# A change to a kernel

A Trainium2 kernel in raw Bass for eight cores. Each change is traced through the code before it is run; then its result is given, and at the end why.

## The inputs

From the reference program:

~~~python
kernel_name = 'mk_xattn_ffn_d4_seqx_r8_1b7636'
~~~

The reference program's inputs, by name, type and shape, before any split over the cores:

~~~text
x: float32 [8, 128, 128]
ctx_1024: float32 [8, 128, 128]
L0_xattn_in_proj_w: float32 [384, 128]
L0_xattn_in_proj_b: float32 [384]
L0_xattn_out_w: float32 [128, 128]
L0_xattn_out_b: float32 [128]
L0_ffn_ln_gamma: float32 [128]
L0_ffn_ln_beta: float32 [128]
L0_ffn_abel_w: float32 [128, 128]
L0_ffn_abel_b: float32 [128]
L0_ffn_moe_gate_w: float32 [128, 8]
L0_ffn_moe_gate_b: float32 [8]
L0_ffn_ew1: float32 [8, 128, 256]
L0_ffn_eb1: float32 [8, 256]
L0_ffn_ew2: float32 [8, 256, 128]
L0_ffn_eb2: float32 [8, 128]
L0_ffn_gens: float32 [3, 128, 128]
L0_ffn_gc_w: float32 [256, 1]
L0_ffn_gc_b: float32 [1]
L1_xattn_Wq: float32 [128, 128]
L1_xattn_bq: float32 [128]
L1_xattn_Wk: float32 [128, 128]
L1_xattn_bk: float32 [128]
L1_xattn_Wv: float32 [128, 128]
L1_xattn_bv: float32 [128]
L1_xattn_Wo: float32 [128, 128]
L1_xattn_bo: float32 [128]
L1_xattn_w1: float32 [64, 3]
L1_xattn_b1: float32 [64]
L1_xattn_w2: float32 [64, 64]
L1_xattn_b2: float32 [64]
L1_xattn_w3: float32 [1, 64]
L1_xattn_b3: float32 [1]
L1_ffn_w1: float32 [8, 512, 128]
L1_ffn_w2: float32 [8, 128, 256]
L1_ffn_router_w: float32 [8, 128]
L2_xattn_Wq: float32 [128, 128]
L2_xattn_Wk: float32 [128, 128]
L2_xattn_Wv: float32 [128, 128]
L2_xattn_Wo: float32 [128, 128]
L2_ffn_w_gate: float32 [512, 128]
L2_ffn_w_up: float32 [512, 128]
L2_ffn_w_down: float32 [128, 512]
L3_xattn_Wq: float32 [128, 512]
L3_xattn_Wkv: float32 [128, 1024]
L3_xattn_null_kv: float32 [2, 64]
L3_xattn_ln_q_g: float32 [512]
L3_xattn_ln_q_b: float32 [512]
L3_xattn_ln_out_g: float32 [512]
L3_xattn_ln_out_b: float32 [512]
L3_xattn_Wout: float32 [512, 128]
L3_ffn_gate_w: float32 [128, 8]
L3_ffn_gate_b: float32 [8]
L3_ffn_w1: float32 [8, 128, 512]
L3_ffn_b1: float32 [8, 512]
L3_ffn_w2: float32 [8, 512, 128]
L3_ffn_b2: float32 [8, 128]
~~~

## The kernel

This version passes the check below. Parts that the changes do not touch are left out, as marked.

~~~python
import concourse.bass as bass
from concourse import mybir
from contextlib import ExitStack
CORES = 8
T, D = 128, 128
NH, HD = 16, 8
GR, HG = 4, 4
E = 8
EPS = 1e-5
NEG = -1.0e30
LOG_T_MIN, LOG_T_MAX = -2.302585092994046, 2.302585092994046
LN2 = 0.6931471805599453
LOG_SCALE = -1.5 * LN2
MAGIC = 1.5 * 2.0 ** 23
LH, LD = 8, 64
INNER = LH * LD
BLOCKS = INNER // 128
SQUARINGS = 4
ROOT = 177.0 ** 0.5
X3 = 2.0 / 3.0
X1, X2 = X3 * (1 + ROOT) / 88, X3 * (1 + ROOT) / 352
X4, X5 = (-271 + 29 * ROOT) / (315 * X3), 11 * (-1 + ROOT) / (1260 * X3)
X6, X7 = 11 * (-9 + ROOT) / (5040 * X3), (89 - ROOT) / (5040 * X3 ** 2)
Y2 = (857 - 58 * ROOT) / 630
CONST_COLS = dict(ident=128, iota8=8, mask4=4, ind16=16, causal_q=128, causal_k=128)
PARAM_COLS = dict(
    l0_wq=128, l0_wk=128, l0_wv=128, l0_bq=1, l0_bk=1, l0_bv=1,
    l0_wo=128, ln_gamma=1, ln_beta=1, abel_w=128, l0_gate=8, l0_gate_b=8, l0_b2=128, gc_a=128, gc_m=128, gc_b=1,
# ... lines 29 to 33 left out
LOADS = [("l0_wq", "l0_bv"), ("l0_wo", "gc_b"), ("l1_wq", "l1_gate"), ("l2_wq", "null_v"), ("l2_wg", "l2_wd"),
         ("l3_wq", "l3_b2")]
ROW_COLS = dict(l0_bo=128, l1_bo=128, abel_b=128)
MOE_W = [(256, 256, 2), (512, 256, 0), (512, 512, 4)]
EXPERTS_PER_LOAD = 2
def places(cols):
    at, out = 0, {}
    for name, width in cols.items():
        out[name] = (at, width)
        at += width
    return out, at
CONST_AT, CONST_N = places(CONST_COLS)
PARAM_AT, PARAM_N = places(PARAM_COLS)
ROW_AT, ROW_N = places(ROW_COLS)
def build(nc, x_in, ctx_in, gens_in, consts_in, params_in, rows_in, moe0_in, moe1_in, moe2_in, out):
    fp32, bf16, u32 = mybir.dt.float32, mybir.dt.bfloat16, mybir.dt.uint32
    ALU, ACT, AX = mybir.AluOpType, mybir.ActivationFunctionType, mybir.AxisListType
    moe_in = [moe0_in, moe1_in, moe2_in]
    HG_SCALE = HD ** -0.5
    ctx = ExitStack()
    with ctx:
        def sb(name, shape, dt=fp32):
            return ctx.enter_context(nc.sbuf_tensor(name, shape, dt))
        def sem(name):
            return ctx.enter_context(nc.semaphore(name))
# ... lines 59 to 66 left out
        assert E * sum(MOE_W[0]) == E // 2 * sum(MOE_W[2])
        def experts_of(tile, m):
            return tile[:].rearrange("p (e n) -> p e n", n=sum(MOE_W[m]))
        def expert(m, e):
            if m == 2 and e >= E // 2:
                return experts_of(moe0, 2)[:, e - E // 2]
            return experts_of([moe0, moe1, moe2][m], m)[:, e]
        early = sb("early", [128, 7, 2 * 3 * D])
        gen, gen2, lift, mid, high, scaled, pw = [early[:, k].rearrange("p (a g n) -> p a g n", a=2, g=3) for k in range(7)]
        pws = [pw, lift]
        late = early[:].rearrange("p k n -> p (k n)")
        def const(name):
            at, n = CONST_AT[name]
            return consts[:, at:at + n]
        def par(name, lo=0, n=None):
            at, width = PARAM_AT[name]
            return params[:, at + lo:at + (width if n is None else lo + n)]
        def row(name, lo=0, n=None):
            at, width = ROW_AT[name]
            return rows[:, at + lo:at + (width if n is None else lo + n)]
        ident = const("ident")
        identb = sb("identb", [128, 128], bf16)
        causq = sb("causq", [128, T], bf16)
        causk = sb("causk", [128, T], bf16)
        ones = sb("ones", [128, 128])
        log_gain = sb("log_gain", [128, 1])
        bn = sb("bn", [T, 6])
        mv = sb("mv", [T, 8, 2])
        veps = sb("veps", [T, 9])
        rstd = sb("rstd", [T, 9])
        neghalf = sb("neghalf", [128, 1])
        xn = sb("xn", [T, 8, D])
        xnT = sb("xnT", [D, 8, T])
        kT = sb("kT", [D, 3, T])
        V = sb("V", [T, 3, D])
        Km = sb("Km", [D, HG * T])
        qT = sb("qT", [D, 2, T])
        rstd_row = sb("rstd_row", [D, T])
        qscaled = sb("qscaled", [D, T])
        Vz = sb("Vz", [T, NH * 128 + 128])
        def head_columns(half, first):
            at = half * 8 * 128 + first
            return Vz[:, at:at + 8 * (128 + HD)].rearrange("p (h s) -> p h s", s=128 + HD)[:, :, 0:HD]
        negmb = sb("negmb", [T, 2, NH], bf16)
        Ex = sb("Ex", [T, NH * T])
        rinv = sb("rinv", [D, T])
        oT = sb("oT", [D, 3, T])
        F = sb("F", [128, 3, NH])
        qsum = sb("qsum", [D, 1])
        ksum = sb("ksum", [D, 1])
        negF = sb("negF", [T, NH])
        w1f = sb("w1f", [128, 3, 64])
        bqs = sb("bqs", [D, 1])
        zsum = sb("zsum", [T, 2, NH])
        zrec = sb("zrec", [T, 3, NH])
        tmlp = sb("tmlp", [64, 2, NH])
        logt = sb("logt", [128, NH])
        tinv = sb("tinv", [128, NH])
        lg = sb("lg", [T, 3, E])
        pr = sb("pr", [T, E])
        mx = sb("mx", [T, 3, 8])
# ... lines 128 to 133 left out
        RING = 4
# ... lines 135 to 177 left out
        bank = [ctx.enter_context(nc.psum_tensor(f"bank{i}", [128, 512], fp32)) for i in range(8)]
# ... lines 179 to 183 left out
        ones_made, vz_made, caus_made, bd_made, ident_made, gamma_made, gwo_made = [sem(n) for n in (
            "ones_made", "vz_made", "caus_made", "bd_made", "ident_made", "gamma_made", "gwo_made")]
# ... lines 186 to 189 left out
        q_ps, q_ready, s_ps, max_ready, st_ps, exp_ready, av_done, oT_ready, out_ps = [
            sem(n) for n in ("q_ps", "q_ready", "s_ps", "max_ready", "st_ps", "exp_ready", "av_done",
                             "oT_ready", "out_ps")]
        vz_ready, tanh_gate = sem("vz_ready"), sem("tanh_gate")
# ... lines 194 to 198 left out
        high_summed, low_summed = sem("high_summed"), sem("low_summed")
        head_exp_ready, rstd_ps, rstd_row_ready, q_scaled = [sem(n) for n in (
            "head_exp_ready", "rstd_ps", "rstd_row_ready", "q_scaled")]
        centred_ready, late_ready = sem("centred_ready"), sem("late_ready")
        wgt_ready, wT_ps, wT_ready, bias_ps = [sem(n) for n in ("wgt_ready", "wT_ps", "wT_ready", "bias_ps")]
# ... lines 204 to 218 left out
        lno_ps, lno_ready, q3_ps, qs_ready, qe_ready, qeT_ps, qeT_ready, o3_ps, o3_ready, o3T_ps, o3T_ready, y3_ps = [sem(n) for n in (
            "lno_ps", "lno_ready", "q3_ps", "qs_ready", "qe_ready", "qeT_ps", "qeT_ready", "o3_ps", "o3_ready", "o3T_ps", "o3T_ready", "y3_ps")]
        block = ctx.enter_context(nc.Block())
        HALVES = [slice(0, INNER // 2), slice(INNER // 2, INNER)]
        HEAD_HALVES = [slice(0, LH // 2), slice(LH // 2, LH)]
        QET_BANKS, O3_BANKS, O3T_BANKS = [1, 0], [2, 4], [3, 1]
        SCALED = 2.0 ** -SQUARINGS
        FOURTH = X2 * SCALED ** 4
        idt6 = ident.unsqueeze(1).broadcast_to([128, 6, 128])
        def flat(a):
            return a.rearrange("p a g n -> p (a g) n")
        TURN = {0: 1, 1: 2, 2: 3, 3: 4, 4: 5, 6: 6, 7: 7}
        CHUNKS = [w2 // 128 for _, w2, _ in MOE_W]
        S_BANKS = [[0, 1, 2, 5], [0, 1, 2, 3], [0, 1, 2, 3]]
        UP_RING = [[0, 1], [0, 1, 5, 3], [0, 1, 2, 3]]
        DOWN_BANKS = [[2, 3, 2, 3, 2, 3, 2, 7], [6, 7, 2], [6, 7]]
        up_at = lambda m, e: bank[UP_RING[m][e % len(UP_RING[m])]]
        down_at = lambda m, e: bank[DOWN_BANKS[m][e % len(DOWN_BANKS[m])]][:, 0:D]
        AV_BANKS = [[2, 5], [2, 3], [1, 2]]
        av_at = lambda K, half: bank[AV_BANKS[K][half]][:, 0:T]
        OUT_BANKS = [3, 5, 5]
        out_of = lambda K: bank[OUT_BANKS[K]][:, 0:D]
        ST_BANKS = [[3, 4, 0, 1], [7, 5, 4, 0], [6, 7, 5, 4]]
        RSTD_BANKS = {2: 0, 3: 6, 4: 5, 7: 6}
        RSTD_ROWS = {2: 1, 3: 2, 4: 3, 7: 4}
        LAG = [2, 3, 2]
        LATE = 6
        @block.sync
        def _(sp):
            def load_params(n):
                first, last = LOADS[n]
                lo, hi = PARAM_AT[first][0], sum(PARAM_AT[last])
                sp.dma_start(params[:, lo:hi], params_in[:, lo:hi]).then_inc(params_loaded[n], 16)
            def load_experts(m):
                for i in range(E // EXPERTS_PER_LOAD):
                    e = slice(EXPERTS_PER_LOAD * i, EXPERTS_PER_LOAD * (i + 1))
                    place, to = experts_of([moe0, moe1, moe2][m], m), e
                    if m == 2 and i >= E // EXPERTS_PER_LOAD // 2:
                        sp.wait_ge(down_ps[0], E)
                        place, to = experts_of(moe0, 2), slice(e.start - E // 2, e.stop - E // 2)
                    sp.dma_start(place[:, to, :], moe_in[m][:, e, :]).then_inc(moe_loaded[m][i], 16)
            sp.dma_start(x[:], x_in).then_inc(x_loaded, 16)
# ... lines 261 to 276 left out
            sp.dma_start(out, x[:]).then_inc(stored, 16)
            sp.wait_ge(stored, 16)
        @block.gpsimd
        def _(pool):
            steps = [0]
            def link(ins):
                steps[0] += 1
                ins.then_inc(pchain, 1)
                pool.wait_ge(pchain, steps[0])
            def deviation(n):
                pool.wait_ge(veps_ready, n + 1 if n < 6 else n)
                nc.gpsimd.tensor_tensor(rstd[:, n:n + 1], veps[:, n:n + 1], neghalf[:], ALU.pow).then_inc(rstd_ready, 1)
            def deviation3(k):
                pool.wait_ge(ve3_ready, k + 1)
                nc.gpsimd.tensor_tensor(rs3[:, k:k + 1], ve3[:, k:k + 1], neghalf[:], ALU.pow).then_inc(rs3_ready, 1)
            nc.gpsimd.memset(ones[:], 1.0).then_inc(ones_made, 1)
            nc.gpsimd.memset(neghalf[:], -0.5).then_inc(neghalf_made, 1)
            nc.gpsimd.memset(log_gain[:], -LN2 - LOG_SCALE).then_inc(ones_made, 1)
            nc.gpsimd.memset(Vz[:], 0.0).then_inc(vz_made, 1)
            pool.wait_ge(vz_made, 1)
            for half in range(2):
                nc.gpsimd.memset(head_columns(half, 64 * (1 - half)), 1.0).then_inc(vz_made, 1)
            def value_columns(K):
                pool.wait_ge(v_ready, K + 1)
                if K:
                    pool.wait_ge(av_done, 2 * K)
                for half in range(2):
                    last = nc.gpsimd.tensor_copy(head_columns(half, 64 * half),
                                                 V[:, K, 64 * half:64 * half + 64].rearrange("p (h d) -> p h d", d=HD))
                last.then_inc(vz_ready, 1)
            def head_keys(K):
                pool.wait_ge(k_ready, K + 1)
                pool.wait_ge(st_ps, GR * K)
                in_group(Km[:], kT[:, K]).then_inc(km_ready, 1)
            def in_group(dst, src):
                return nc.gpsimd.tensor_tensor(dst.rearrange("p (s t) -> p s t", s=HG), src.unsqueeze(1).broadcast_to([D, HG, T]),
                                               const("mask4").unsqueeze(2).broadcast_to([D, HG, T]), ALU.mult)
            def weight_quant(k):
                w = par(("l2_wg", "l2_wu", "l2_wd")[k])
                link(nc.gpsimd.tensor_scalar(wr[:, 0], w, wsc[:, 1, k:k + 1], MAGIC, ALU.mult, ALU.add))
                link(nc.gpsimd.tensor_scalar(wr[:, 1], wr[:, 0], MAGIC, 1.0, ALU.subtract, ALU.min))
                nc.gpsimd.tensor_scalar(wq[:, k, :], wr[:, 1], -1.0, None, ALU.max).then_inc(wq_ready, 1)
                pool.wait_ge(wq_ready, k + 1)
            pool.wait_ge(neghalf_made, 1)
            deviation(0)
            pool.wait_ge(consts_loaded, 16)
            pool.wait_ge(gens_loaded, 16)
            link(nc.gpsimd.tensor_scalar(flat(scaled), flat(gen), X5 / X4 * SCALED, 0.0, ALU.mult, ALU.add))
            link(nc.gpsimd.tensor_tensor(flat(high), flat(scaled), idt6, ALU.add))
            value_columns(0)
            pool.wait_ge(gen2_ready, 2)
            link(nc.gpsimd.tensor_scalar(flat(scaled), flat(gen2), X6 / X4 * SCALED ** 2, 0.0, ALU.mult, ALU.add))
            link(nc.gpsimd.tensor_tensor(flat(high), flat(scaled), flat(high), ALU.add))
            nc.gpsimd.tensor_scalar(flat(scaled), flat(gen), SCALED, 0.0, ALU.mult, ALU.add).then_inc(high_summed, 1)
            pool.wait_ge(high_summed, 1)
            link(nc.gpsimd.tensor_tensor(flat(pw), flat(scaled), idt6, ALU.add))
            link(nc.gpsimd.tensor_scalar(flat(scaled), flat(gen2), Y2 * SCALED ** 2, 0.0, ALU.mult, ALU.add))
            nc.gpsimd.tensor_tensor(flat(pw), flat(scaled), flat(pw), ALU.add).then_inc(low_summed, 1)
            pool.wait_ge(params_loaded[1], 16)
            nc.gpsimd.tensor_scalar(gammac[:], par("ln_gamma"), (1.0 + EPS) ** -0.5, None, ALU.mult).then_inc(gamma_made, 1)
            deviation(1)
            pool.wait_ge(mv_ready, 1)
            pool.wait_ge(x_ready, 1)
            link(nc.gpsimd.tensor_tensor(rstd[:, 8:9], veps[:, 8:9], neghalf[:], ALU.pow))
            link(nc.gpsimd.tensor_scalar(xres[:, 0], x[:], mv[:, 1, 0:1], rstd[:, 8:9], ALU.subtract, ALU.mult))
            link(nc.gpsimd.tensor_tensor(xres[:, 1], xres[:, 0], x[:], ALU.add))
            value_columns(1)
            pool.wait_ge(abel_ready, 1)
            nc.gpsimd.tensor_scalar(abel[:, 1], abel[:, 0], 0.5, None, ALU.mult).then_inc(xres_ready, 1)
            pool.wait_ge(xres_ready, 1)
            nc.gpsimd.tensor_tensor(xres[:, 2], xres[:, 1], abel[:, 1], ALU.add).then_inc(xres_ready, 1)
            pool.wait_ge(masks_loaded, 16)
            nc.gpsimd.tensor_copy(causq[:], const("causal_q"))
            nc.gpsimd.tensor_copy(causk[:], const("causal_k")).then_inc(caus_made, 1)
            head_keys(1)
            pool.wait_ge(params_loaded[2], 16)
            for a, gain in enumerate((1.0 / (T * T), -1.0 / T, 1.0 / ((T - 1) * T))):
                nc.gpsimd.tensor_scalar(w1f[:, a], par("t_w1", 64 * a, 64), gain, None, ALU.mult).then_inc(w1_made, 1)
            nc.gpsimd.tensor_scalar(bqs[:], par("l1_bq"), HG_SCALE, None, ALU.mult).then_inc(w1_made, 1)
            deviation(2)
            pool.wait_ge(sq_ready, SQUARINGS + 2)
            nc.gpsimd.memset(Bd, 0.0).then_inc(bd_made, 1)
            pool.wait_ge(null_ready, 1)
            nc.gpsimd.tensor_tensor(nullpart, km[:, 3].unsqueeze(2).broadcast_to([128, BLOCKS, LD]),
                                    par("null_v").unsqueeze(1).broadcast_to([128, BLOCKS, LD]), ALU.mult).then_inc(null_made, 1)
# ... lines 362 to 364 left out
            deviation(4)
            pool.wait_ge(q_ready, 3)
            pool.wait_ge(wsc_ready, 1)
            weight_quant(0)
            weight_quant(1)
            deviation(5)
            weight_quant(2)
            pool.wait_ge(params_loaded[5], 16)
            nc.gpsimd.tensor_tensor(gwo, par("l3_wo").rearrange("p (j d) -> p j d", j=BLOCKS),
                                    par("lno_g").unsqueeze(2).broadcast_to([128, BLOCKS, D]), ALU.mult).then_inc(gwo_made, 1)
# ... lines 375 to 378 left out
        def _(act):
            copy = lambda dst, src: nc.scalar.activation(dst, src, ACT.Copy)
            def norm_turned(n):
                act.wait_ge(xnT_ps, TURN[n])
                src = bank[4][:, xnT_at]
                if n in (3, 7):
                    copy(rstd_row[:], src).then_inc(centred_ready, 1)
                else:
                    copy(xnT[:, n], src).then_inc(xnT_ready, 1)
# ... lines 388 to 402 left out
            def values_copied(K, ps):
                copy(V[:, K], bank[ps][:, 128:256]).then_inc(v_ready, 1)
            def attention(K):
# ... lines 406 to 415 left out
                if K == 1:
# ... lines 417 to 421 left out
                    linear_keys()
                    for r in range(GR):
                        act.wait_ge(negF_ready, r + 1)
                        for h in range(HG * r, HG * (r + 1)):
                            if h == NH - 2:
                                last.then_inc(stat_half, 1)
                            last = nc.scalar.activation(Ein[:, T * h:T * (h + 1)],
                                                        bank[S_BANKS[1][r]][:, T * (h % HG):T * (h % HG + 1)],
                                                        ACT.Exp, bias=negF[:, h:h + 1],
                                                        accum_out=zsum[:, 0, h:h + 1])
                        last.then_inc(stat_ready, 1)
                    act.preload_act_table(ACT.Gelu)
                    for k in range(2):
                        act.wait_ge(mlp_ps, k + 1)
                        nc.scalar.activation(tmlp[:, k, :], bank[2][0:64, NH * k:NH * (k + 1)], ACT.Gelu,
                                             bias=par(f"t_b{k + 1}")[0:64]).then_inc(mlp_ready, 1)
                    act.preload_act_table(ACT.Exp)
                    act.wait_ge(logt_ready, 1)
                    act.wait_ge(ones_made, 2)
                    act.wait_ge(st_ps, 2 * GR)
                    nc.scalar.activation(tinv[:], logt[:], ACT.Exp, scale=-1.0, bias=log_gain[:]).then_inc(tinv_ready, 1)
                    act.wait_ge(tinv_ready, 1)
                    for h in range(HG):
                        nc.scalar.activation(Ex[:, T * h:T * (h + 1)], bank[ST_BANKS[1][0]][:, T * h:T * (h + 1)], ACT.Exp,
                                             scale=tinv[:, h:h + 1]).then_inc(head_exp_ready, 1)
                    for r in range(1, GR):
                        cols = slice(HG * T * r, HG * T * (r + 1))
                        act.wait_ge(ein_ready, r)
                        last = nc.scalar.activation(Ex[:, cols], Ein[:, cols], ACT.Exp)
                        last.then_inc(exp_ready, 2 if r == 1 else 1)
                else:
                    if K == 0:
                        nc.scalar.activation(qT[:, 0], src, ACT.Identity, bias=par("l0_bq")).then_inc(q_ready, 1)
                        values_copied(0, 3)
                        for a in range(2):
                            act.wait_ge(gen_ps, a + 1)
                            copy(gen2[:, a], bank[6 + a][:, 0:384].rearrange("p (g n) -> p g n", g=3)).then_inc(gen2_ready, 1)
                    for r in range(GR):
                        act.wait_ge(st_ps, GR * K + r + 1)
                        if K and r == 0:
                            act.wait_ge(av_done, 2 * K)
                        nc.scalar.activation(Ex[:, HG * T * r:HG * T * (r + 1)], bank[ST_BANKS[K][r]][:], ACT.Exp,
                                             scale=HG_SCALE).then_inc(exp_ready, 1)
                    if K == 0:
                        act.preload_act_table(ACT.Gelu)
            def squared_half(k, a):
                act.wait_ge(sq_ps, 2 * k + a + 1)
                return copy(pws[(k + 1) % 2][:, a], bank[6 + a][:, 0:384].rearrange("p (g n) -> p g n", g=3))
            def linear_keys():
                act.wait_ge(kmax_ready, 3)
                for j in range(BLOCKS):
                    nc.scalar.activation(EkT[:, j], bank[6][:, T * j:T * (j + 1)], ACT.Exp, bias=km[:, 1, j:j + 1],
                                         accum_out=km[:, 2, j:j + 1])
                nc.scalar.activation(km[:, 3], km[:, 0], ACT.Exp).then_inc(ekT_ready, 1)
            def experts(m):
                if m:
                    norm_turned([1, 3, 7][m])
                def router():
                    act.wait_ge(gap_ready, m + 1)
                    if m == 1:
                        nc.scalar.activation(pr[:], lg[:, 1], ACT.Exp, bias=sm[:, 1, 0:1],
                                             accum_out=sm[:, 1, 1:2]).then_inc(gap_done, 1)
                    else:
                        nc.scalar.activation(sm[:, m, 1:2], sm[:, m, 0:1], ACT.Tanh, scale=0.5).then_inc(gap_done, 1)
# ... lines 486 to 489 left out
                for e in range(E):
                    if m != 1 and e == 3:
                        act.wait_ge(wT_ps, 1 if m == 0 else 2)
                        if m == 0:
# ... lines 494 to 523 left out
            def bit_ffn():
                act.preload_act_table(ACT.Silu)
                act.wait_ge(gu_ps, 1)
                act.wait_ge(asc_ready, 1)
                for c in HALVES:
                    nc.scalar.activation(hgate[:, c], bank[0][:, c], ACT.Silu, scale=asc[:, 4:5]).then_inc(gate_ready, 1)
                act.preload_act_table(ACT.Exp)
# ... lines 531 to 559 left out
        def _(dve):
            steps = [0]
            def link(ins):
                steps[0] += 1
                ins.then_inc(dchain, 1)
                dve.wait_ge(dchain, steps[0])
            def signal(ins):
                steps[0] += 1
                ins.then_inc(dchain, 1)
                return steps[0]
# ... lines 570 to 597 left out
            def series_fourth():
                dve.wait_ge(gens_loaded, 16)
                dve.wait_ge(gen2_ready, 2)
                nc.vector.scalar_tensor_tensor(flat(lift), flat(gen), X1 / (X2 * SCALED), flat(gen2), ALU.mult,
                                               ALU.add).then_inc(lift_ready, 1)
            def halves(ps):
                return [(a, bank[ps + a][:, 0:384].rearrange("p (g n) -> p g n", g=3)) for a in range(2)]
            def series_eighth():
                dve.wait_ge(gen_ps, 3)
                dve.wait_ge(high_summed, 1)
                for a, fourth in halves(6):
                    nc.vector.scalar_tensor_tensor(mid[:, a], gen2[:, a], X3 * SCALED ** 2 / FOURTH, fourth, ALU.mult, ALU.add)
                    last = nc.vector.scalar_tensor_tensor(high[:, a], fourth, X7 / X4 * FOURTH, high[:, a], ALU.mult, ALU.add)
                last.then_inc(mid_ready, 1)
            def series_sum(a):
                dve.wait_ge(gen_ps, 4 + a)
                dve.wait_ge(low_summed, 1)
                nc.vector.scalar_tensor_tensor(pw[:, a], bank[6 + a][:, 0:384].rearrange("p (g n) -> p g n", g=3), X4 * FOURTH,
                                               pw[:, a], ALU.mult, ALU.add).then_inc(pw_ready, 1)
# ... lines 617 to 629 left out
            def rotation_step(k):
                dve.wait_ge(sq_ps, 2 * SQUARINGS + k)
                nc.vector.tensor_copy([rot23, rot][k][:, 0:D], bank[6][:, 0:128]).then_inc(sq_ready, 1)
                if k == 1:
                    dve.wait_ge(sq_ready, SQUARINGS + 2)
                    nc.vector.scalar_tensor_tensor(gjunk[:, 1], rot[:, 0:D], 1.0, par("gc_m"), ALU.mult, ALU.mult,
                                                   accum_out=rot[:, D:D + 1]).then_inc(sq_ready, 1)
            def attention(K):
# ... lines 638 to 647 left out
                    dve.wait_ge(rstd_row_ready, K)
                    dve.wait_ge(q_ps, K + 1)
                    if K == 1:
                        nc.vector.scalar_tensor_tensor(qscaled[:], bank[4][:, q_at], HG_SCALE, rstd_row[:], ALU.mult,
                                                       ALU.mult).then_inc(q_scaled, 1)
                    else:
                        nc.vector.tensor_tensor(qT[:, 1], bank[4][:, q_at], rstd_row[:], ALU.mult).then_inc(q_ready, 1)
                if K == 1:
                    linear_key_shift()
                    statistics()
                else:
                    for r in range(GR):
                        dve.wait_ge(s_ps, GR * K + r + 1)
                        nc.vector.tensor_reduce(negmb[:, K // 2, HG * r:HG * (r + 1)],
                                                bank[S_BANKS[K][r]][:].rearrange("p (s t) -> p s t", s=HG), AX.X, ALU.max,
                                                negate=True).then_inc(max_ready, 1)
                if K == 0:
                    series_fourth()
                for half in range(2):
                    dve.wait_ge(av_done, 2 * K + half + 1)
                    mine, other = slice(64 * half, 64 * half + 64), slice(64 - 64 * half, 128 - 64 * half)
                    link(nc.vector.reciprocal(rinv[mine], av_at(K, half)[other]))
                    last = nc.vector.tensor_tensor(oT[mine, K], av_at(K, half)[mine], rinv[mine], ALU.mult)
                    if K == 0 and half == 0:
                        series_eighth()
                last.then_inc(oT_ready, 1)
                if K == 0:
                    series_sum(0)
                dve.wait_ge(out_ps, K + 1)
            def residual(K):
                sums[0] += 1
                nc.vector.tensor_copy(x[:], out_of(K)).then_inc(x_ready, 1)
            def link_x(ins):
                sums[0] += 1
                ins.then_inc(x_ready, 1)
                dve.wait_ge(x_ready, sums[0])
            sums = [0]
            def masked_keys():
                dve.wait_ge(params_loaded[0], 16)
                dve.wait_ge(k_ready, 1)
                nc.vector.tensor_tensor(Km[:].rearrange("p (s t) -> p s t", s=HG), kT[:, 0].unsqueeze(1).broadcast_to([D, HG, T]),
                                        mask, ALU.mult).then_inc(km_ready, 1)
            def statistics():
                def squares(first, end):
                    dve.wait_ge(stat_half, 1) if end == NH - 2 else dve.wait_ge(stat_ready, (end - 1) // HG + 1)
                    for h in range(first, end):
                        e = Ein[:, T * h:T * (h + 1)]
                        last = nc.vector.scalar_tensor_tensor(Ex[:, T * h:T * (h + 1)], e, 1.0, e, ALU.mult, ALU.mult,
                                                              accum_out=zsum[:, 1, h:h + 1])
                    return last
                dve.wait_ge(q_ready, 2)
                dve.wait_ge(k_ready, 2)
                nc.vector.tensor_scalar(F[:, 0], const("ind16"), qsum[:], ksum[:], ALU.mult, ALU.mult).then_inc(feat_ready, 1)
                def maxima(r):
                    dve.wait_ge(s_ps, GR + r + 1)
                    nc.vector.tensor_reduce(negF[:, HG * r:HG * (r + 1)], bank[S_BANKS[1][r]][:].rearrange("p (s t) -> p s t", t=T),
                                            AX.X, ALU.max, negate=True).then_inc(negF_ready, 1)
                maxima(0)
                maxima(1)
                maxima(2)
                squares(0, HG)
                maxima(3)
                squares(HG, 2 * HG)
                squares(2 * HG, 3 * HG)
                squares(NH - HG, NH - 2)
                dve.wait_ge(stat_ready, GR)
                inverse = signal(nc.vector.reciprocal(zrec[:, 0], zsum[:, 0]))
                squares(NH - 2, NH - 1)
# ... lines 716 to 726 left out
                for r in range(1, GR):
                    dve.wait_ge(st_ps, GR + r + 1)
                    nc.vector.tensor_tensor(Ein[:, HG * T * r:HG * T * (r + 1)].rearrange("p (s t) -> p s t", s=HG),
                                            bank[ST_BANKS[1][r]][:].rearrange("p (s t) -> p s t", s=HG),
# ... lines 731 to 733 left out
            def linear_key_maxima():
                dve.wait_ge(kT3_ps, 1)
                dve.wait_ge(params_loaded[3], 16)
                nc.vector.tensor_reduce(km[:, 0], bank[6][:].rearrange("p (j t) -> p j t", j=BLOCKS), AX.X,
                                        ALU.max).then_inc(kmax_ready, 1)
            def linear_key_shift():
                dve.wait_ge(kmax_ready, 1)
                link(nc.vector.tensor_tensor(km[:, 0], km[:, 0], par("null_k"), ALU.max))
                nc.vector.tensor_scalar(km[:, 1], km[:, 0], -1.0, None, ALU.mult).then_inc(kmax_ready, 1)
                dve.wait_ge(kmax_ready, 2)
                nc.vector.tensor_tensor(km[:, 0], par("null_k"), km[:, 1], ALU.add).then_inc(kmax_ready, 1)
            def linear_sums():
                dve.wait_ge(ekT_ready, 1)
                link(nc.vector.tensor_tensor(km[:, 2], km[:, 2], km[:, 3], ALU.add))
                link(nc.vector.reciprocal(km[:, 4], km[:, 2]))
                nc.vector.tensor_scalar(km[:, 4], km[:, 4], 8.0, None, ALU.mult).then_inc(null_ready, 1)
# ... lines 750 to 835 left out
            def gated_first(t):
                src = up_at(1, t)
                dve.wait_ge(tanh_gate, t + 1)
                if t >= RING:
                    dve.wait_ge(down_ps[1], t - RING + 1)
                gates[t] = signal(nc.vector.scalar_tensor_tensor(hg[:, t % RING], hg[:, t % RING], 1.0, src[:, 0:256], ALU.add,
                                                                 ALU.mult))
            def gated(t):
                dve.wait_ge(dchain, gates[t])
                nc.vector.tensor_tensor(hs[:, t % RING, 0:256], up_at(1, t)[:, 256:512], hg[:, t % RING], ALU.mult)\
                    .then_inc(h_ready[1], 1)
            gates = {}
            def gate_scores(m):
                dve.wait_ge(lg_ps, m + 1)
                src = bank[4][:, lg_at]
                s = sm[:, m]
                if m == 1:
                    link(nc.vector.tensor_copy(lg[:, 1], src))
                    nc.vector.tensor_reduce(s[:, 0:1], lg[:, 1], AX.X, ALU.max, negate=True).then_inc(gap_ready, 1)
                else:
                    link(nc.vector.tensor_tensor(lg[:, m], src, par("l0_gate_b" if m == 0 else "l3_gate_b"), ALU.add))
                    link(nc.vector.max(mx[:, m], lg[:, m]))
                    nc.vector.tensor_tensor(s[:, 0:1], mx[:, m, 1:2], mx[:, m, 0:1], ALU.subtract).then_inc(gap_ready, 1)
            def top_softmax(m, first, second):
                weights, inverse, total = lg[:, m], sm[:, m, 2:3], sm[:, m, 1:2]
                dve.wait_ge(gap_done, m + 1)
                inverted = signal(nc.vector.reciprocal(inverse, total))
                first()
                dve.wait_ge(dchain, inverted)
                halved = signal(nc.vector.tensor_scalar(weights, pr[:], inverse, 0.5, ALU.mult, ALU.mult))
                second()
                dve.wait_ge(dchain, halved)
                link(nc.vector.max(mx[:, m], weights))
            def gate_weights(m, first=None, second=None):
                s = sm[:, m]
                found = signal(nc.vector.max_index(ix[:, m], mx[:, m], lg[:, m]))
# ... lines 872 to 888 left out
            def wgt_step(ins, m):
                ins.then_inc(wgt_ready, 1)
                dve.wait_ge(wgt_ready, m + 1)
            def weight_scales():
                dve.wait_ge(wtot_ps, 1)
                link(nc.vector.tensor_scalar(wsc[:, 0], bank[4][:, 0:3], 1.0 / (D * 512), 1e-5, ALU.mult, ALU.max))
                nc.vector.reciprocal(wsc[:, 1], wsc[:, 0]).then_inc(wsc_ready, 1)
            def quant_scales(sc, guard):
                link(nc.vector.tensor_scalar(sc[:, 1:2], sc[:, 0:1], guard, 1.0 / 127.0, ALU.max, ALU.mult))
                link(nc.vector.reciprocal(sc[:, 2:3], sc[:, 1:2]))
# ... lines 899 to 986 left out
        def _(pe):
            mm = nc.tensor.matmul
            def keys_values(K, ps):
                wk, wv = par(f"l{K}_wk"), par(f"l{K}_wv")
                if K == 0:
                    pe.wait_ge(ctx_loaded, 16)
                    pe.wait_ge(params_loaded[0], 16)
                mm(bank[ps][:, 0:128], wk, ctxT[:], start=True, stop=True)
                mm(bank[ps][:, 128:256], ctxT[:], wv, start=True, stop=True).then_inc(kv_ps, 1)
            def turn_norm(n):
                pe.wait_ge(xn_ready, n + 1)
                nc.tensor.transpose(bank[4][:, xnT_at], xn[:, n], ident).then_inc(xnT_ps, 1)
            def scale_row(n):
                pe.wait_ge(rstd_ready, n + 1 if n < 6 else n)
                mm(bank[RSTD_BANKS[n]][:, 0:T], rstd[:, n:n + 1].broadcast_to([T, D]), ident, start=True,
                   stop=True).then_inc(rstd_ps, 1)
            def attention(K):
# ... lines 1004 to 1020 left out
                def scores(r):
                    rr = slice(32 * r, 32 * r + 32)
                    dst = bank[S_BANKS[K][r]]
                    mm(dst[:], qT[rr, K // 2], Km[rr], start=K < 2, stop=True).then_inc(s_ps, 1)
                def scores_turned(*groups):
                    for s in range(HG):
                        cols = slice(T * s, T * (s + 1))
                        for r in groups:
                            rr = slice(32 * r, 32 * r + 32)
                            mm(bank[ST_BANKS[K][r]][:, cols], Km[rr, cols], qT[rr, K // 2], start=K < 2 and s == 0,
                               stop=True, skip_group_check=True)
                def less_maxima(r):
                    if K == 1:
                        pe.wait_ge(negF_ready, r + 1)
                    else:
                        pe.wait_ge(max_ready, GR * (K // 2) + r + 1)
                    dst = bank[ST_BANKS[K][r]]
                    for s in range(HG):
                        h = HG * r + s
                        shift, unit = (negF[:, h:h + 1], ident) if K == 1 else (negmb[:, K // 2, h:h + 1], identb[:])
                        last = mm(dst[:, T * s:T * (s + 1)], shift.broadcast_to([T, T]), unit,
                                  start=False, stop=True, skip_group_check=True)
                    last.then_inc(st_ps, 1)
                def values(r):
                    if r == 0:
                        pe.wait_ge(vz_ready, K + 1)
                    if K != 1 or r:
                        pe.wait_ge(exp_ready, g + r + 1)
                    for h in range(HG * r, HG * (r + 1)):
                        half = h // 8
                        if K == 1 and r == 0:
                            pe.wait_ge(head_exp_ready, h + 1)
                        last = mm(av_at(K, half), Vz[:, 128 * h:128 * (h + 1)], Ex[:, T * h:T * (h + 1)],
                                  start=h % 8 == 0, stop=h % 8 == 7)
                    if r % 2 == 1:
                        last.then_inc(av_done, 1)
                pe.wait_ge(q_ready, K + 1)
                pe.wait_ge(km_ready, K + 1)
                if K == 1:
                    for r in range(GR):
                        scores(r)
                    scores_turned(0, 1, 2)
                    pe.wait_ge(ekT_ready, 1)
                    for j in range(BLOCKS):
                        last = nc.tensor.transpose(bank[6][:, 128 * j:128 * (j + 1)], EkT[:, j], ident)
                    last.then_inc(ek_ps, 1)
                    less_maxima(0)
                    pe.wait_ge(stat_ready, 1)
                    scores_turned(3)
                    for r in range(1, GR):
                        less_maxima(r)
                    pe.wait_ge(stat_ready, 3)
                    keep_clock(1, 1)
                    pe.wait_ge(w1_made, 3)
                    hidden = bank[2][0:64, 0:NH]
                    for k in range(2):
                        mm(hidden, w1f[0:1, 2], neghalf[0:1].broadcast_to([1, NH]), start=k == 0, stop=False)
                    pe.wait_ge(feat_ready, 1)
                    mm(hidden, w1f[:, 0], F[:, 0], start=False, stop=False)
                    mm(hidden, w1f[:, 1], negF[:], start=False, stop=False)
                    pe.wait_ge(feat_ready, 2)
                    mm(hidden, w1f[:, 2], F[:, 2], start=False, stop=True).then_inc(mlp_ps, 1)
                    keep_clock(2, 1)
                    pe.wait_ge(mlp_ready, 1)
                    mm(bank[2][0:64, NH:2 * NH], par("t_w2")[0:64], tmlp[:, 0], start=True, stop=True).then_inc(mlp_ps, 1)
                    keep_clock(1, 1)
                    mm(bank[3][:, 0:NH], ones[0:1], par("t_b3")[0:1].broadcast_to([1, NH]), start=True, stop=False)
                    pe.wait_ge(mlp_ready, 2)
                    mm(bank[3][:, 0:NH], par("t_w3")[0:64], tmlp[:, 1], start=False, stop=True).then_inc(mlp_ps, 1)
                    pe.wait_ge(ek_ready, 1)
                    pe.wait_ge(v3_ready, 1)
                    for j in range(BLOCKS):
                        cols = slice(128 * j, 128 * (j + 1))
                        last = mm(bank[6][:, cols], Ek[:, cols], V3[:, cols], start=True, stop=True)
                    last.then_inc(ctx_ps, 1)
# ... lines 1096 to 1138 left out
                if K == 0:
                    pe.wait_ge(mid_ready, 1)
                    for a in range(2):
                        product_half(mid, high, 6, a).then_inc(gen_ps, 1)
                pe.wait_ge(oT_ready, K + 1)
                mm(out_of(K), oT[:, K], par(f"l{K}_wo"), start=False, stop=True).then_inc(out_ps, 1)
            def causal(r):
                mm(bank[S_BANKS[2][r]][:], identb[:], causq[:].unsqueeze(1).broadcast_to([128, HG, T]), start=True, stop=False)
            def causal_turned(r):
                mm(bank[ST_BANKS[2][r]][:], identb[:], causk[:].unsqueeze(1).broadcast_to([128, HG, T]), start=True, stop=True)
            def keep_clock(n, ps=7):
                for _ in range(n):
                    mm(bank[ps][:, 0:128], ones[:], ones[:], start=True, stop=True)
            def linear_keys():
                pe.wait_ge(params_loaded[3], 16)
                for j in range(BLOCKS):
                    last = mm(bank[6][:, T * j:T * (j + 1)], par("l3_wk", 128 * j, 128), ctxT[:], start=True, stop=True)
                last.then_inc(kT3_ps, 1)
            def linear_values():
                pe.wait_ge(params_loaded[3], 16)
                mm(bank[7][:], ctxT[:], par("l3_wv"), start=True, stop=True).then_inc(v3_ps, 1)
            def product_half(left, right, ps, a):
                for k in range(3):
                    last = mm(bank[ps + a][:, 128 * k:128 * k + 128], left[:, 1 - a, k, :], right[:, a, k, :], start=True,
                              stop=True)
                return last
            def product(left, right, ps):
                product_half(left, right, ps, 0)
                return product_half(left, right, ps, 1)
# ... lines 1168 to 1181 left out
            def turned(k):
                pe.wait_ge(turn_ready, k)
                for i in range(3):
                    last = nc.tensor.transpose(bank[7][:, 128 * i:128 * (i + 1)], pws[(k + 1) % 2][:, 0, i, :], ident)
                last.then_inc(sq_ps, 1)
            def rotation_step(k):
                pe.wait_ge(sq_ready, SQUARINGS + k)
                mm(bank[6][:, 0:128], pw[:, 1, 1 - k, :], pw[:, 0, 2, :] if k == 0 else rot23[:], start=True,
                   stop=True).then_inc(sq_ps, 1)
            def experts(m):
# ... lines 1192 to 1200 left out
                def router():
                    mm(bank[4][:, lg_at], xnT[:, n], par(["l0_gate", "l1_gate", "l3_gate"][m]), start=True,
                       stop=True).then_inc(lg_ps, 1)
                if m == 0:
                    router()
                    mm(bank[5][:, 0:128], ones[0:1, 0:T], row("abel_b"), start=True, stop=False)
                    mm(bank[5][:, 0:128], xnT[:, n], par("abel_w"), start=False, stop=True).then_inc(abel_ps, 1)
                def up(e):
                    ring = len(UP_RING[m])
                    if e % EXPERTS_PER_LOAD == 0:
                        pe.wait_ge(moe_loaded[m][e // EXPERTS_PER_LOAD], 16)
                    if e >= ring:
                        pe.wait_ge(h_ready[m], e - ring + 1)
                    for c in range(w1 // 128):
                        cols = slice(128 * c, 128 * (c + 1))
                        last = mm(up_at(m, e)[:, cols], expert(m, e)[:, cols], xnT[:, n], start=True, stop=True)
                    last.then_inc(up_ps[m], 1)
# ... lines 1218 to 1231 left out
                def router_turned():
                    pe.wait_ge(wgt_ready, m + 1)
                    if m == 0:
                        pe.wait_ge(abel_ready, 1)
                        for i in range(2):
                            mm(bank[4][:, T * i:T * (i + 1)], wgt[:, 0, LATE + i:LATE + i + 1].broadcast_to([T, D]), ident,
                               start=True, stop=True)
                    nc.tensor.transpose(bank[4][0:E, oT_at], wgt[:, m], ident).then_inc(wT_ps, 1)
                def second_biases():
                    pe.wait_ge(wT_ready, 1 if m == 0 else 2)
                    mm(bank[5][:, 0:D], wT[:], par("l0_b2" if m == 0 else "l3_b2")[0:E], start=True, stop=True).then_inc(bias_ps, 1)
# ... lines 1243 to 1261 left out
                if m == 0:
# ... lines 1263 to 1268 left out
                    pe.wait_ge(yT_ready, 1)
                    mm(bank[5][:, 128:129 + D], yT[:], rot[:], start=False, stop=True).then_inc(r_ps, 1)
            def bit_ffn():
                pe.wait_ge(xq_ready, 1)
# ... lines 1273 to 1358 left out
            keep_clock(7)
            experts(2)
def kernel(**inputs):
    import numpy as np
    import concourse.bacc as bacc
    from concourse.bass_utils import run_bass_kernel_spmd
    g = {k: np.asarray(v) for k, v in inputs.items()}
    def col(v):
        v = np.reshape(v, (-1,))
        if v.shape[0] < 128:
            v = np.concatenate([v, np.zeros((128 - v.shape[0],), v.dtype)])
        return np.reshape(v, (-1, 128)).T
    def wide(v, k=128):
        return np.broadcast_to(np.reshape(v, (1, -1)), (k, v.size))
    def pad(a):
        return np.concatenate([a, np.zeros((128 - a.shape[0], a.shape[1]), a.dtype)])
    def chunks(a):
        return np.concatenate(np.split(a, a.shape[0] // 128), axis=1)
    p = {}
    w, b = g["L0_xattn_in_proj_w"], g["L0_xattn_in_proj_b"]
    for n, c in enumerate("qkv"):
        p[f"l0_w{c}"] = w[D * n:D * (n + 1)].T
    p["l0_wo"] = g["L0_xattn_out_w"].T
    p["l0_bq"], p["l0_bk"], p["l0_bv"] = col(b[0:D]), col(b[D:2 * D]), col(b[2 * D:])
    p["ln_gamma"], p["ln_beta"] = col(g["L0_ffn_ln_gamma"]), col(g["L0_ffn_ln_beta"])
    p["abel_w"] = g["L0_ffn_abel_w"]
    p["l0_gate"], p["l0_gate_b"] = g["L0_ffn_moe_gate_w"], wide(g["L0_ffn_moe_gate_b"])
    p["gc_a"], p["gc_m"], p["gc_b"] = wide(g["L0_ffn_gc_w"][:D]), wide(g["L0_ffn_gc_w"][D:]), wide(g["L0_ffn_gc_b"])
    for c in "qkvo":
        p[f"l1_w{c}"], p[f"l2_w{c}"] = g[f"L1_xattn_W{c}"].T, g[f"L2_xattn_W{c}"].T
    p["l1_bq"], p["l1_bk"], p["l1_bv"] = [col(g[f"L1_xattn_b{c}"]) for c in "qkv"]
    p["t_w1"] = wide(np.ascontiguousarray(g["L1_xattn_w1"].T))
    p["t_b1"], p["t_b2"] = col(g["L1_xattn_b1"]), col(g["L1_xattn_b2"])
    p["t_w2"] = pad(g["L1_xattn_w2"].T)
    p["t_w3"] = pad(np.broadcast_to(g["L1_xattn_w3"].T, (64, 128)))
    p["t_b3"] = wide(g["L1_xattn_b3"])
    p["l1_gate"] = g["L1_ffn_router_w"].T
    p["l2_wg"], p["l2_wu"], p["l2_wd"] = g["L2_ffn_w_gate"].T, g["L2_ffn_w_up"].T, chunks(g["L2_ffn_w_down"].T)
    p["l3_wq"], p["l3_wk"], p["l3_wv"] = g["L3_xattn_Wq"], g["L3_xattn_Wkv"][:, :INNER], g["L3_xattn_Wkv"][:, INNER:]
    p["l3_wo"] = chunks(g["L3_xattn_Wout"])
    nk, nv = g["L3_xattn_null_kv"][0], g["L3_xattn_null_kv"][1]
    p["null_k"], p["null_v"] = col(np.concatenate([nk] * LH)), wide(nv)
    p["lnq_g"], p["lnq_b"] = wide(g["L3_xattn_ln_q_g"]), wide(g["L3_xattn_ln_q_b"])
    p["lno_g"], p["lno_b"] = col(g["L3_xattn_ln_out_g"]), col(g["L3_xattn_ln_out_b"])
    p["l3_gate"], p["l3_gate_b"] = g["L3_ffn_gate_w"], wide(g["L3_ffn_gate_b"])
    p["l0_b2"], p["l3_b2"] = pad(g["L0_ffn_eb2"]), pad(g["L3_ffn_b2"])
    params = np.concatenate([p[name] for name in PARAM_COLS], axis=1)
    r = dict(l0_bo=g["L0_xattn_out_b"], l1_bo=g["L1_xattn_bo"],
             abel_b=g["L0_ffn_abel_b"])
    rows = np.concatenate([np.reshape(r[name], (1, -1)) for name in ROW_COLS], axis=1)
    part = np.arange(128)
    c = dict(ident=np.eye(128), iota8=np.broadcast_to(np.arange(8), (128, 8)),
             mask4=(part[:, None] // HD % HG == np.arange(HG)), ind16=(part[:, None] // HD == np.arange(NH)),
             causal_q=np.where(part[None, :] > part[:, None], NEG, 0.0),
             causal_k=np.where(part[:, None] > part[None, :], NEG, 0.0))
    consts = np.concatenate([c[name].astype(np.float32) for name in CONST_COLS], axis=1)
    def first(w1):
        return w1.transpose(1, 0, 2)
    def second(w2):
        e, h, d = w2.shape
        return w2.reshape(e, h // 128, 128, d).transpose(2, 0, 1, 3).reshape(128, e, h // 128 * d)
    def first_bias(b1):
        return b1.reshape(b1.shape[0], -1, 128).transpose(2, 0, 1)
    gens = g["L0_ffn_gens"]
    shared = dict(
        gens_in=np.stack([gens, gens.transpose(0, 2, 1)]).transpose(2, 0, 1, 3),
        consts_in=consts, params_in=params, rows_in=rows,
        moe0_in=np.concatenate([first(g["L0_ffn_ew1"]), second(g["L0_ffn_ew2"]), first_bias(g["L0_ffn_eb1"])], axis=2),
        moe1_in=np.concatenate([first(g["L1_ffn_w1"].transpose(0, 2, 1)), second(g["L1_ffn_w2"].transpose(0, 2, 1))], axis=2),
        moe2_in=np.concatenate([first(g["L3_ffn_w1"]), second(g["L3_ffn_w2"]), first_bias(g["L3_ffn_b1"])], axis=2))
    shared = {k: np.ascontiguousarray(a) for k, a in shared.items()}
    in_maps = [dict(x_in=np.ascontiguousarray(g["x"][i]), ctx_in=np.ascontiguousarray(g["ctx_1024"][i].T), **shared)
               for i in range(CORES)]
    nc = bacc.Bacc("TRN2", target_bir_lowering=False, num_devices=CORES)
    args = [nc.dram_tensor(k, a.shape, mybir.dt.from_np(a.dtype), kind="ExternalInput").ap() for k, a in in_maps[0].items()]
    args.append(nc.dram_tensor("out", (T, D), mybir.dt.float32, kind="ExternalOutput").ap())
# ... lines 1435 to 1438 left out
~~~

## The check

Each version is built for the chip and then run in the instruction-level simulator with its race detector on. The run must end, and the outputs must be finite and agree with the reference within bounds. A version can fail by a data race, a semaphore race, a deadlock, NaN or inf, wrong values, a read of memory that it has not written, or a refusal by the build. The simulator fills memory that was never written with NaN and refuses most reads of bytes that still belong to an earlier tile.

## Change 1, to the kernel above

~~~diff
--- before.py
+++ after.py
@@ -103,10 +103,11 @@
         qT = sb("qT", [D, 2, T])
         rstd_row = sb("rstd_row", [D, T])
         qscaled = sb("qscaled", [D, T])
-        Vz = sb("Vz", [T, NH * 128 + 128])
-        def head_columns(half, first):
-            at = half * 8 * 128 + first
-            return Vz[:, at:at + 8 * (128 + HD)].rearrange("p (h s) -> p h s", s=128 + HD)[:, :, 0:HD]
+        TILE = 32
+        Vz = sb("Vz", [T, GR * (HG * TILE + HD)])
+        Oz = sb("Oz", [T, GR * (TILE + HD)])
+        head_columns = Vz[:].rearrange("p (r n) -> p r n", r=GR)[:, :, 0:HG * TILE].rearrange("p r (s n) -> p r s n", s=HG)
+        one_columns = Oz[:].rearrange("p (r n) -> p r n", r=GR)[:, :, 0:HD]
         negmb = sb("negmb", [T, 2, NH], bf16)
         Ex = sb("Ex", [T, NH * T])
         rinv = sb("rinv", [D, T])
@@ -234,8 +235,8 @@
         DOWN_BANKS = [[2, 3, 2, 3, 2, 3, 2, 7], [6, 7, 2], [6, 7]]
         up_at = lambda m, e: bank[UP_RING[m][e % len(UP_RING[m])]]
         down_at = lambda m, e: bank[DOWN_BANKS[m][e % len(DOWN_BANKS[m])]][:, 0:D]
-        AV_BANKS = [[2, 5], [2, 3], [1, 2]]
-        av_at = lambda K, half: bank[AV_BANKS[K][half]][:, 0:T]
+        AV_BANKS = [2, 2, 1]
+        values_at, sums_at = [lambda K, i=i: bank[AV_BANKS[K]][:, T * i:T * (i + 1)] for i in range(2)]
         OUT_BANKS = [3, 5, 5]
         out_of = lambda K: bank[OUT_BANKS[K]][:, 0:D]
         ST_BANKS = [[3, 4, 0, 1], [7, 5, 4, 0], [6, 7, 5, 4]]
@@ -292,18 +293,15 @@
             nc.gpsimd.memset(ones[:], 1.0).then_inc(ones_made, 1)
             nc.gpsimd.memset(neghalf[:], -0.5).then_inc(neghalf_made, 1)
             nc.gpsimd.memset(log_gain[:], -LN2 - LOG_SCALE).then_inc(ones_made, 1)
+            nc.gpsimd.memset(Oz[:], 0.0).then_inc(vz_made, 1)
             nc.gpsimd.memset(Vz[:], 0.0).then_inc(vz_made, 1)
             pool.wait_ge(vz_made, 1)
-            for half in range(2):
-                nc.gpsimd.memset(head_columns(half, 64 * (1 - half)), 1.0).then_inc(vz_made, 1)
+            nc.gpsimd.memset(one_columns, 1.0).then_inc(vz_made, 1)
             def value_columns(K):
                 pool.wait_ge(v_ready, K + 1)
                 if K:
-                    pool.wait_ge(av_done, 2 * K)
-                for half in range(2):
-                    last = nc.gpsimd.tensor_copy(head_columns(half, 64 * half),
-                                                 V[:, K, 64 * half:64 * half + 64].rearrange("p (h d) -> p h d", d=HD))
-                last.then_inc(vz_ready, 1)
+                    pool.wait_ge(av_done, K)
+                nc.gpsimd.tensor_copy(head_columns[:, :, :, 0:HD], V[:, K].rearrange("p (r s d) -> p r s d", r=GR, s=HG)).then_inc(vz_ready, 1)
             def head_keys(K):
                 pool.wait_ge(k_ready, K + 1)
                 pool.wait_ge(st_ps, GR * K)
@@ -459,7 +457,7 @@
                     for r in range(GR):
                         act.wait_ge(st_ps, GR * K + r + 1)
                         if K and r == 0:
-                            act.wait_ge(av_done, 2 * K)
+                            act.wait_ge(av_done, K)
                         nc.scalar.activation(Ex[:, HG * T * r:HG * T * (r + 1)], bank[ST_BANKS[K][r]][:], ACT.Exp,
                                              scale=HG_SCALE).then_inc(exp_ready, 1)
                     if K == 0:
@@ -663,14 +661,11 @@
                                                 negate=True).then_inc(max_ready, 1)
                 if K == 0:
                     series_fourth()
-                for half in range(2):
-                    dve.wait_ge(av_done, 2 * K + half + 1)
-                    mine, other = slice(64 * half, 64 * half + 64), slice(64 - 64 * half, 128 - 64 * half)
-                    link(nc.vector.reciprocal(rinv[mine], av_at(K, half)[other]))
-                    last = nc.vector.tensor_tensor(oT[mine, K], av_at(K, half)[mine], rinv[mine], ALU.mult)
-                    if K == 0 and half == 0:
-                        series_eighth()
-                last.then_inc(oT_ready, 1)
+                if K == 0:
+                    series_eighth()
+                dve.wait_ge(av_done, K + 1)
+                link(nc.vector.reciprocal(rinv[:], sums_at(K)))
+                nc.vector.tensor_tensor(oT[:, K], values_at(K), rinv[:], ALU.mult).then_inc(oT_ready, 1)
                 if K == 0:
                     series_sum(0)
                 dve.wait_ge(out_ps, K + 1)
@@ -1046,13 +1041,16 @@
                         pe.wait_ge(vz_ready, K + 1)
                     if K != 1 or r:
                         pe.wait_ge(exp_ready, g + r + 1)
-                    for h in range(HG * r, HG * (r + 1)):
-                        half = h // 8
+                    def onto(dst, s, left, first):
+                        tile, h = slice(TILE * s, TILE * (s + 1)), HG * r + s
+                        return mm(dst[tile], left, Ex[:, T * h:T * (h + 1)], start=first, stop=True, skip_group_check=True)
+                    for s in range(HG):
                         if K == 1 and r == 0:
-                            pe.wait_ge(head_exp_ready, h + 1)
-                        last = mm(av_at(K, half), Vz[:, 128 * h:128 * (h + 1)], Ex[:, T * h:T * (h + 1)],
-                                  start=h % 8 == 0, stop=h % 8 == 7)
-                    if r % 2 == 1:
+                            pe.wait_ge(head_exp_ready, s + 1)
+                        onto(values_at(K), s, Vz[:, TILE * (HG * r + s):TILE * (HG * r + s + 1)], r == 0)
+                    for s in range(HG):
+                        last = onto(sums_at(K), s, Oz[:, TILE * r:TILE * (r + 1)], False)
+                    if r == GR - 1:
                         last.then_inc(av_done, 1)
                 pe.wait_ge(q_ready, K + 1)
                 pe.wait_ge(km_ready, K + 1)
@@ -1374,19 +1372,23 @@
         return np.concatenate([a, np.zeros((128 - a.shape[0], a.shape[1]), a.dtype)])
     def chunks(a):
         return np.concatenate(np.split(a, a.shape[0] // 128), axis=1)
+    def by_tiles(a):
+        return a.reshape(GR, HG, HD, -1).transpose(1, 0, 2, 3).reshape(D, -1)
     p = {}
     w, b = g["L0_xattn_in_proj_w"], g["L0_xattn_in_proj_b"]
     for n, c in enumerate("qkv"):
         p[f"l0_w{c}"] = w[D * n:D * (n + 1)].T
-    p["l0_wo"] = g["L0_xattn_out_w"].T
-    p["l0_bq"], p["l0_bk"], p["l0_bv"] = col(b[0:D]), col(b[D:2 * D]), col(b[2 * D:])
+    p["l0_wo"] = by_tiles(g["L0_xattn_out_w"].T)
+    p["l0_bq"], p["l0_bk"], p["l0_bv"] = col(b[0:D]), col(b[D:2 * D]), by_tiles(col(b[2 * D:]))
     p["ln_gamma"], p["ln_beta"] = col(g["L0_ffn_ln_gamma"]), col(g["L0_ffn_ln_beta"])
     p["abel_w"] = g["L0_ffn_abel_w"]
     p["l0_gate"], p["l0_gate_b"] = g["L0_ffn_moe_gate_w"], wide(g["L0_ffn_moe_gate_b"])
     p["gc_a"], p["gc_m"], p["gc_b"] = wide(g["L0_ffn_gc_w"][:D]), wide(g["L0_ffn_gc_w"][D:]), wide(g["L0_ffn_gc_b"])
-    for c in "qkvo":
+    for c in "qkv":
         p[f"l1_w{c}"], p[f"l2_w{c}"] = g[f"L1_xattn_W{c}"].T, g[f"L2_xattn_W{c}"].T
+    p["l1_wo"], p["l2_wo"] = by_tiles(g["L1_xattn_Wo"].T), by_tiles(g["L2_xattn_Wo"].T)
     p["l1_bq"], p["l1_bk"], p["l1_bv"] = [col(g[f"L1_xattn_b{c}"]) for c in "qkv"]
+    p["l1_bv"] = by_tiles(p["l1_bv"])
     p["t_w1"] = wide(np.ascontiguousarray(g["L1_xattn_w1"].T))
     p["t_b1"], p["t_b2"] = col(g["L1_xattn_b1"]), col(g["L1_xattn_b2"])
     p["t_w2"] = pad(g["L1_xattn_w2"].T)
~~~

### Trace

1. The hunks in order, without judgement.
   - SBUF: `Vz` shrinks to [T, 544]. `Oz` [T, 160] is new. `head_columns` becomes a view, and `one_columns` is added.
   - PSUM: `AV_BANKS` goes from two banks per layer to one, [2, 2, 1], with `values_at` on columns 0:128 and `sums_at` on 128:256.
   - Pool: a memset of `Oz` is added, one ones-memset replaces two, `value_columns` waits `av_done >= K`, and one copy replaces two.
   - ACT: its wait becomes `av_done >= K`.
   - DVE: `series_eighth` moves ahead of the `av_done` wait. One reciprocal and one multiply cover 128 partitions.
   - PE: `values` writes 32-partition tiles, and `av_done` rises once per layer.
   - Host: `by_tiles` permutes the rows of three `wo` and of `l0_bv` and `l1_bv`.

2. Do the column windows pick the right head? `head_columns` for (r, s) starts at 136r+32s. The matmul reads 128r+32s for 32 columns, so the values sit at offset 8r.
   - r=0, s=0: window 0:32, values 0:8.
   - r=2, s=1: window 288:320, values 304:312, offset 16. The previous head is at 272:280 and the next at 336:344, both outside.
   - r=3, s=3: window 480:512, values 504:512.
   - At a group boundary, r=1, s=0: window 128:160, values 136:144. The preceding head (0,3) is at 96:104.

   Every other column in a window is the zero of the memset. The copy never writes outside its eight columns, so layers 1 and 2 keep those zeros.

3. The same for `Oz`: ones at 40r for 8 columns, window 32r for 32. r=0 has ones 0:8; r=1 has window 32:64 and ones 40:48; r=3 has window 96:128 and ones 120:128. Neighbours lie outside. `sums_at` partition 32s+8r+d therefore receives the sum of head 4r+s, and `values_at` receives feature d of that head in the same partition. After r=3 all 32 rows of each tile have a positive sum, so the reciprocal meets no zero.

4. Does the host order match? `a.reshape(GR, HG, HD, -1).transpose(1, 0, 2, 3)` gives row 32s+8r+d, which is the partition order of `oT`. `wv` is unpermuted, and the copy's source `p (r s d)` takes head 4r+s, matching `Ex` at `h = HG * r + s`. The value biases are permuted like the rows of `wo`. Their consumer is in left-out lines; a product of bias and `wo` would be unchanged by a common permutation.

5. Do the accumulation flags work with values and sums in one bank? At r=0 the four value matmuls have `start=True`, one per quadrant. Each clears the bits of the whole bank in its own quadrant. The PSUM page of the Trainium skill gives that clearing as bank by written quadrants. Tile s=1 does not touch quadrant 0, so it does not clear s=0's bits.

   The sums follow with `start=False`, find clear bits and overwrite. At r=1, 2 and 3 both halves find set bits and add. The order matters: had a sum come before its quadrant's start, it would be lost, but the loop over values finishes first. `skip_group_check=True` is on every one.

6. Are the tiles legal? Output partitions start at 0, 32, 64 and 96, with 32 stationary columns each and K=128. The Trainium skill's TensorE page allows those four starts as column tiles. All use the same full row range, so the hazard between row tiles does not arise. The moving operand is [128,128] and the output is 512 bytes wide inside one 2 KiB bank.

7. The Pool memsets: can `pool.wait_ge(vz_made, 1)` be met by the wrong increment? `Oz` is issued first and `Vz` second on one FIFO engine, so the first increment is that of `Oz`, which is the one the ones-memset needs. The total is 1+1+1 = 3, equal to the old 1+2, so an unseen wait for 3 still holds.

   What then orders the `Vz` memset before `value_columns(0)`? The two `link` calls in front wait for later Pool instructions. By then each core has passed its share of the memset, and the copy stays in each core's own partitions. PE waits `vz_ready`, incremented by a later Pool instruction than both memsets and the ones. The passing code leans on the same in-order completion when `caus_made` covers `causq`.

8. `av_done` trips: layer 0 ends at 1, layer 1 at 2, layer 2 at 3. `value_columns(1)` waits 1 and `value_columns(2)` waits 2, so `Vz` is no longer being read. ACT at K=2 waits 2 before writing `Ex`. DVE waits 1, 2, 3. The squares of layer 1 overwrite `Ex` only after DVE has passed 1, which now comes after the last matmul of layer 0. An unseen wait on the old counts would hang, but none is printed.

9. Can the moved `series_eighth` deadlock? It needs `gen_ps >= 3` and `high_summed >= 1`. Pool reaches `high_summed` from `v_ready` and `gen2_ready`, both from ACT. The third `gen_ps` increment is in left-out PE lines; its visible DVE input is `lift`, signalled by `series_fourth` just before. The PE lines shown in `values` wait on `vz_ready` and `exp_ready`, and neither comes from an instruction behind `series_eighth`. The removed `av_done` wait did not guard its operands: `gen2` was waited for in `series_fourth`, `high` by `high_summed`, banks 6 and 7 by `gen_ps`. PE's `mid_ready` is now served no later.

10. Do the banks collide? The retained banks 2, 2, 1 are the old first-half banks, already written from r=0.
    - Layer 0: bank 2 also held scores group 2. DVE's maximum of it gates `less_maxima(2)`; the lines placing that against `values(0)` are left out, but the first write to the bank is where it was.
    - Layer 1: bank 2 held the hidden sums read by ACT, and PE waits `mlp_ready` 2 before proceeding.
    - New is that DVE reads the bank later, after all the groups. The next printed PE steps are, in layer 0, the two `product_half` calls behind `mid_ready`, in banks 6 and 7, and then in every layer the output product behind `oT_ready`, in bank 3 or 5.

    Any early writer of bank 2 or 1 between `values(3)` and that wait would be in left-out lines. Banks 5, 3 and 2 are merely released.

11. DVE operands: the reciprocal reads one PSUM tensor into SBUF, and the multiply has one PSUM and one SBUF input, all starting at partition 0. `link` waits for `rinv` before use. The Pool copy has steps 136, 32, 1, three free dimensions, in SBUF only. `head_exp_ready` for r=0 is waited at s+1, equal to the former h+1, and the sums run after all four.

12. Weighing: the windows, the permutation, the written bits and the counts all close. The riskiest new access is the `start=False` sum in the bank shared with the values. It is closed by `r == 0` on the four value matmuls issued before the sums, one per quadrant. The remaining doubt lies in left-out attention lines and in the builder's handling of the partition-96 output. The forecast is a pass.

Verdict before the run: it passes the check (chance of passing: 80 in 100).

### Result

The version passed the check.

## Why change 1 passed

A near version produced NaN or inf:

~~~text
NonfiniteError: rinv has 12288 nonfinite elements, 75%
~~~

From that version to this one:

~~~diff
--- before.py
+++ after.py
@@ -107,5 +107,5 @@
         Vz = sb("Vz", [T, GR * (HG * TILE + HD)])
         Oz = sb("Oz", [T, GR * (TILE + HD)])
-        by_group = Vz[:].rearrange("p (r n) -> p r n", r=GR)[:, :, 0:HG * TILE].rearrange("p r (s n) -> p r s n", s=HG)
+        head_columns = Vz[:].rearrange("p (r n) -> p r n", r=GR)[:, :, 0:HG * TILE].rearrange("p r (s n) -> p r s n", s=HG)
         one_columns = Oz[:].rearrange("p (r n) -> p r n", r=GR)[:, :, 0:HD]
         negmb = sb("negmb", [T, 2, NH], bf16)
@@ -302,5 +302,5 @@
                 if K:
                     pool.wait_ge(av_done, K)
-                nc.gpsimd.tensor_copy(by_group[:, :, :, 0:HD], V[:, K].rearrange("p (r s d) -> p r s d", r=GR, s=HG)).then_inc(vz_ready, 1)
+                nc.gpsimd.tensor_copy(head_columns[:, :, :, 0:HD], V[:, K].rearrange("p (r s d) -> p r s d", r=GR, s=HG)).then_inc(vz_ready, 1)
             def head_keys(K):
                 pool.wait_ge(k_ready, K + 1)
@@ -1043,13 +1043,12 @@
                         pe.wait_ge(exp_ready, g + r + 1)
                     def onto(dst, s, left, first):
-                        h = HG * r + s
-                        tile = slice(TILE * s, TILE * (s + 1))
+                        tile, h = slice(TILE * s, TILE * (s + 1)), HG * r + s
                         return mm(dst[tile], left, Ex[:, T * h:T * (h + 1)], start=first, stop=True, skip_group_check=True)
                     for s in range(HG):
                         if K == 1 and r == 0:
                             pe.wait_ge(head_exp_ready, s + 1)
-                        onto(values_at(K), s, by_group[:, r, s], r == 0)
+                        onto(values_at(K), s, Vz[:, TILE * (HG * r + s):TILE * (HG * r + s + 1)], r == 0)
                     for s in range(HG):
-                        last = onto(sums_at(K), s, Oz[:, (TILE + HD) * r:(TILE + HD) * r + TILE], False)
+                        last = onto(sums_at(K), s, Oz[:, TILE * r:TILE * (r + 1)], False)
                     if r == GR - 1:
                         last.then_inc(av_done, 1)
~~~

Four heads now share each 32-partition output tile, so everything rests on the mismatch between storage pitch and read pitch. Storage steps `HG * TILE + HD` = 136 per group in `Vz` and `TILE + HD` = 40 in `Oz`. The reads step 128 and 32, through `Vz[:, TILE * (HG * r + s):TILE * (HG * r + s + 1)]` and `Oz[:, TILE * r:TILE * (r + 1)]`. The window therefore slides back 8 columns per group, and group r lands on rows 8r to 8r+7 of tile s. Over r = 0 to 3 all 32 rows get a positive sum.

The near version read at the storage pitch: `by_group[:, r, s]` and `Oz[:, (TILE + HD) * r:(TILE + HD) * r + TILE]`. Its ones always sat in window columns 0:8. All four groups added into the first 8 rows of each tile, and 24 rows summed only zeros. `nc.vector.reciprocal(rinv[:], sums_at(K))` then gave inf on 4 × 24 = 96 partitions; 96 × 128 = 12288 of 16384 is exactly the message's 75%. The value heads would also have piled up in those 8 rows.

The deciding rule is column arithmetic in the code. The shared bank holds by the Trainium skill's PSUM page: `first_mm` clears per bank and written quadrant. The four value matmuls at `r == 0` come before the first sums, which overwrite and then add.

The trace in hindsight. The forecast was right. Steps 2 and 3 decided it: the windows at 128r+32s and 32r, recounted, give offset 8r, and step 3 says outright that the reciprocal meets no zero, which is the near version's fault. Step 5 closes the shared bank on the written bits. Steps 4, 8, 9 and 10 leaned in part on left-out lines: the consumer of the value biases, unseen waits on `av_done`, the third `gen_ps`, and other users of banks 1 and 2. The simulator's pass settles these for the check; a chip run is not run.

To carry over. When several heads are packed into one matmul tile by zero-padded windows, compute storage pitch against read pitch for the first, middle and last group, and check that every output row of a sum that is later inverted receives a nonzero column.
